# A change to a kernel

A Trainium2 kernel in raw Bass. Each change is traced through the code before it is run; then its result is given, and at the end why.

## The inputs

From the reference program:

~~~python
kernel_name = 'mk_flamingo_gated_d1_seqx_r2_7b05c7'
~~~

The reference program's inputs, by name, type and shape:

~~~text
x: float32 [4, 2048, 512]
ctx_1024: float32 [4, 154, 512]
g_xattn: float32 [1]
g_ffn: float32 [1]
L0_xattn_Wq: float32 [512, 512]
L0_xattn_bq: float32 [512]
L0_xattn_Wkv: float32 [1024, 512]
L0_xattn_bkv: float32 [1024]
L0_xattn_Wo: float32 [512, 512]
L0_xattn_bo: float32 [512]
L0_ffn_w1: float32 [2048, 512]
L0_ffn_b1: float32 [2048]
L0_ffn_w2: float32 [512, 2048]
L0_ffn_b2: float32 [512]
~~~

## The kernel

This version passes the check below. Parts that the changes do not touch are left out, as marked.

~~~python
from contextlib import ExitStack
import concourse.bass as bass
from concourse import mybir
F32 = mybir.dt.float32
F16 = mybir.dt.float16
F8 = mybir.dt.float8e4
U32 = mybir.dt.uint32
ALU = mybir.AluOpType
ACT = mybir.ActivationFunctionType
AX = mybir.AxisListType
ABSMAX = bass.bass_isa.ReduceOp.absmax
P = 128
C = 512
KT = C // P
NH, DH = 16, 32
GH = P // DH
HID = 2048
HT = HID // P
TILES = 4
CHUNK = TILES * P
DMA = 16
STACK = 3
HALF_COLS = CHUNK // 2
PASSES = ((0, 0), (0, 1), (1, 0))
XS = 256.0
LN_EPS = 1e-5
TINY = 1e-30
PROB_LOG = 4.1588830833596715
SHIFT = 2.0 ** 14
Q_LOG, K_LOG = 10, 12
W_LOG = 13
PERIOD = 28
XLOAD_AT = [-40, -38, -36, -34]
LN1_STAT_AT = [-33, -30, -27, -24]
LN1_APPLY_AT = [-32, -29, -26, -23]
XSPLIT_AT = [-31, -28, -25, -22]
XTURN_AT = [-30, -27, -24, -21]
Q_AT = [-12, -10, -8, -6]
STACK_OUT_AT = [-8, -4]
STACK_IN_AT = [-7, -3]
MAX_AT = [-10, -9, -8, -7, -6, -5, -4, -3, -2, -1, 2, 3, 4, 5, 10, 11]
SHIFT_AT = [-3, 11]
KBLK_AT = [-15]
KST_AT = [-16, -2]
VBLK_AT = [-24]
LEFT_AT = [0, 7, 14, 21]
MAIN_AT = [7 * m + 1 + h for m in range(KT) for h in range(GH)]
LEFT_AWAY_AT = [2, 9, 16, 23]
LEFT_BACK_AT = [3, 10, 17, 24]
VALUE_AT = [7, 14, 21, 28]
NORMAL_AT = [7, 8, 14, 15, 21, 22, 28, 29]
SPLIT_Y_AT = [9, 16, 23, 30]
RELOAD_AT = [28, 29, 30, 31]
RESID_AT = [30, 31, 32, 33]
O_AT = [33, 34, 35, 36]
LN2_AT = [34, 35, 36, 37]
X2TURN_AT = [35, 36, 37, 38]
HIDDEN_AT = [41, 42, 43, 45, 47, 49, 51, 52, 53, 54, 55, 56, 57, 58, 59, 60]
FFN_AT = [65, 66, 67, 68]
STORE_AT = [66, 67, 68, 69]
FIRST, LAST = -12, 70
MAX_OWN = {0: [-12, -11, -10, -9, -8, -7, -6, -5, -4, -3, -2, -1, 0, 1, 2, 3], 1: [18, 19, 20, 21, 22, 23, 24, 25, 27, 29, 30, 30, 33, 34, 38, 39]}
SHIFT_OWN = {0: [-4, 4], 1: [26, 42]}
LN1_STAT_OWN = {1: [-1, 1, 3, 5]}
LN1_APPLY_OWN = {1: [1, 4, 6, 7]}
XSPLIT_OWN = {1: [3, 7, 11, 11]}
XTURN_OWN = {1: [5, 10, 15, 15]}
Q_OWN = {1: [16, 17, 21, 27]}
STACK_OUT_OWN = {1: [19, 27]}
STACK_IN_OWN = {1: [21, 31]}
SPLIT_Y_OWN = {0: [12, 16, 25, 30]}
RELOAD_OWN = {0: [19, 23, 25, 28]}
RESID_OWN = {0: [27, 32, 33, 35]}
O_OWN = {0: [33, 35, 36, 37]}
LN2_OWN = {0: [35, 36, 37, 38]}
X2TURN_OWN = {0: [36, 39, 39, 39]}
KV_STEPS = {4: [-4, -4, -3, -2], 5: [-1, 1, 1, 2], 6: [3, 5, 5, 6], 7: [5, 5, 6, 7], 8: [8, 8, 9, 9], 9: [9, 10, 10, 11], 10: [11, 12, 12, 12], 11: [14, 15, 15, 16], 12: [18, 19, 19, 19]}
Q_STEPS = {2: [-12, -11, -10, -9], 3: [-8, -7, -6, -5]}
KSTACK_AT = {0: -12, 1: -11, 2: -10, 3: -9, 4: -8, 5: -7, 6: -6, 7: -5}
KEYS_OUT_AT = {0: 21}
GATE_AT = {0: -4}
BIAS_AT = {0: -3}
W1_SUM = {1: -9, 2: -7, 3: -2}
WQ_HI = {0: -8}
WQ_LO = {0: -1}
W_FOLD = {0: 1}
WO_HI = {0: 15}
WO_LO = {0: 18}
W1_HI = {0: 11, 1: 20, 2: 24, 3: 30}
W1_LO = {0: 13, 1: 26, 2: 26, 3: 38}
W2_LOAD = {0: 27, 1: 47, 2: 49, 3: 53}
W2_PART = {0: 43, 1: 49, 2: 52, 3: 56}
def build(nc, x, ctx_t, g_xattn, g_ffn, wq_t, bq, wk_t, bk, wv_t, bv, wo_t, bo, w1_t, b1, w2_t, b2, out):
    NB, NK = ctx_t.shape[2], ctx_t.shape[3]
    NCH = x.shape[0] // CHUNK
    CPB = NCH // NB
    LEFT = NK - P
    KW = P + DH
    HALF = NB // 2 * NK
    HK = 2 * NK
    x_dram = x.rearrange("(n p) d -> n p d", p=P)
    out_dram = out.rearrange("(n p) d -> n p d", p=P)
    with ExitStack() as es:
        def sb(name, shape, dt):
            return es.enter_context(nc.sbuf_tensor(name, shape, dt))
        def sem(name):
            return es.enter_context(nc.semaphore(name))
        w1 = sb("w1", [P, 4, 2, KT, C], F16)
        w2 = sb("w2", [P, HT, C], F8)
        wq = sb("wq", [P, 2, KT, C], F16)
        wo = sb("wo", [P, 2, KT, C], F16)
        kst = sb("kst", [P, 2, KT, NB * NK], F16)
        kcat = sb("kcat", [P, NH, KW], F16)
        kblk = sb("kblk", [P, KT, GH * NK], F16)
        vmain = sb("vmain", [P, NB, 2, C], F16)
        vleft = sb("vleft", [P, 2, C], F16)
        ones = sb("ones", [P, DH], F16)
        vstack = sb("vstack", [P, 2, C], F16)
        ones_stack = sb("ones_stack", [P, DH], F16)
        pstack = sb("pstack", [P, GH, CHUNK], F16)
        qstack = sb("qstack", [P, NH, CHUNK], F16)
        qparts = sb("qparts", [P, 2, KT, CHUNK], F16)
        resid = sb("resid", [P, 2, TILES, C], F32)
        xin = sb("xin", [P, TILES, C], F32)
        x16 = sb("x16", [P, 2, 2, C], F16)
        xT = sb("xT", [P, 2, KT, CHUNK], F16)
        late_a = sb("late_a", [P, 2048], F32)
        late_b = sb("late_b", [P, 2048], F32)
        pmain = sb("pmain", [P, GH, 2, CHUNK], F16)
        pleft = sb("pleft", [P, 2, CHUNK], F16)
        p32 = sb("p32", [P, 2, CHUNK], F32)
        y32 = sb("y32", [P, CHUNK], F32)
        yT = sb("yT", [P, 2, KT, CHUNK], F16)
        xn2 = sb("xn2", [P, C], F32)
        x2_16 = sb("x2_16", [P, 2, 2, C], F16)
        ffn16 = sb("ffn16", [P, C], F16)
        q32 = sb("q32", [P, CHUNK], F32)
        gbo = sb("gbo", [P, C], F32)
        bq2 = sb("bq2", [P, C], F16)
        smax = sb("smax", [P, 2, 2 * GH, TILES], F32)
        neg16 = sb("neg16", [P, 32], F16)
        negT = sb("negT", [P, 2, 32], F16)
        bns = sb("bns", [P, 2, 6], F32)
        mv1 = sb("mv1", [P, TILES, 2], F32)
        mv2 = sb("mv2", [P, TILES, 2], F32)
        rs1 = sb("rs1", [P, TILES, 2], F32)
        rs2 = sb("rs2", [P, TILES, 2], F32)
        minus_half = sb("minus_half", [P, 1], F32)
        prob_log = sb("prob_log", [P, 1], F32)
        bias_in = sb("bias_in", [P, 12], F32)
        b1_sb = sb("b1_sb", [P, HT], F32)
        gates = sb("gates", [P, 2], F32)
        bias_s = sb("bias_s", [P, 8], F32)
        mag = sb("mag", [P, 32], F32)
        fold_a = sb("fold_a", [P, 32], F32)
        fold_b = sb("fold_b", [P, 8], F32)
        sums = sb("sums", [P, 32], F32)
        amax = sb("amax", [P, 32], F32)
        pw = sb("pw", [P, 8], F32)
        rp = sb("rp", [P, 8], F32)
        ident = sb("ident", [P, P], F32)
        ident16 = sb("ident16", [P, P], F16)
        sc = sb("sc", [P, 16], F32)
        wsc = sb("wsc", [P, 4, 2], F32)
        q_rows = nc.dram_tensor("q_rows", (2, 2, P, 2, CHUNK), F16).ap()
        k_rows = nc.dram_tensor("k_rows", (2, P, KT, NB * NK), F16).ap()
        left_rows = nc.dram_tensor("left_rows", (2, P, 2, CHUNK), F16).ap()
        x2T = late_a[:].bitcast(F16).rearrange("p (a k t) -> p a k t", a=2, k=KT)
        hT = late_b[:].bitcast(F8).rearrange("p (j t) -> p j t", j=HT)
        resid_stage = [resid[:, n].rearrange("p t n -> p (t n)") for n in range(2)]
        w2_raw = w2[:].rearrange("p j n -> p (j n)").bitcast(F32)
        wq_raw = yT[:].rearrange("p a k t -> p (a k t)").bitcast(F32)
        wo_raw = resid_stage[1]
        w1_stage = [resid_stage[0], late_a[:], late_b[:], w2_raw]
        w2_stage = resid_stage[1]
        w1_flat = w1[:].rearrange("p q a k n -> p (q a k n)").bitcast(F32)
        WKV, CTX = KT * C, KT * NB * NK
        wk_raw, wv_raw = w1_flat[:, 0:WKV], w1_flat[:, WKV:2 * WKV]
        ctx_raw = w1_flat[:, 2 * WKV:2 * WKV + CTX]
        ctx_left = w1_flat[:, 2 * WKV + CTX:2 * WKV + CTX + KT * NB * LEFT]
        xT_raw = xT[:].rearrange("p a k t -> p (a k t)").bitcast(F32).rearrange("p (k t) -> p k t", k=KT)
        kv_stage = x2_16[:].rearrange("p t a n -> p (t a n)").bitcast(F32)
        bv32 = xn2[:]
        b2_raw = x16[:, 1].rearrange("p a n -> p (a n)").bitcast(F32)
        def bank(name):
            return es.enter_context(nc.psum_tensor(name, [P, 512], F32))
        m_ps = es.enter_context(nc.psum_tensor("m_ps", [P, 2, 512], F32))
        s_ps = [bank("s_ps0"), bank("s_ps1")]
        d_ps = bank("d_ps")
        y_ps = bank("y_ps")
        ring = [bank("ring0"), bank("ring1")]
        score_view = m_ps[:, :, 0:HK].rearrange("p a (h k) -> p a h k", h=2)
        x_in = [sem(f"x_in{t}") for t in range(TILES)]
        resid_in = [sem(f"resid_in{t}") for t in range(TILES)]
        stored = [sem(f"stored{t}") for t in range(TILES)]
        stack_in = [sem("stack_in0"), sem("stack_in1")]
        stack_out = [sem("stack_out0"), sem("stack_out1")]
        keys_out = sem("keys_out")
        shift_in = [sem("shift_in0"), sem("shift_in1")]
        xt_in = [sem("xt_in0"), sem("xt_in1")]
        x2t_in = [sem("x2t_in0"), sem("x2t_in1")]
        kblk_in, vstack_in = sem("kblk_in"), sem("vstack_in")
        left_away, left_back = sem("left_away"), sem("left_back")
        kcat_in = [sem("kcat_in0"), sem("kcat_in1")]
        ln1_bn, ln1_stats, ln1_var, ln1_rs, ln1_done = (sem("ln1_" + n) for n in ("bn", "stats", "var", "rs", "done"))
        ln2_bn, ln2_stats, ln2_var, ln2_rs, ln2_done = (sem("ln2_" + n) for n in ("bn", "stats", "var", "rs", "done"))
        x_hi_done, x_split = sem("x_hi_done"), sem("x_split")
        x2_hi_done, x2_split = sem("x2_hi_done"), sem("x2_split")
        q_done, q_moved, q_hi, q_lo = sem("q_done"), sem("q_moved"), sem("q_hi"), sem("q_lo")
        scored, maxed, negated, shifted = sem("scored"), sem("maxed"), sem("negated"), sem("shifted")
        lifted, exped, prob_lo = sem("lifted"), sem("exped"), sem("prob_lo")
        den_done, inverted = sem("den_done"), sem("inverted")
        valued, y_scaled, y_hi_done, y_lo_done = sem("valued"), sem("y_scaled"), sem("y_hi_done"), sem("y_lo_done")
        o_done, o_moved, resid_ready = sem("o_done"), sem("o_moved"), sem("resid_ready")
        hid_done, hid_moved = sem("hid_done"), sem("hid_moved")
        ffn_done, ffn_moved, out_ready = sem("ffn_done"), sem("ffn_moved"), sem("out_ready")
        w_in = {n: sem("in_" + n) for n in ("bias", "bv", "gates", "small", "ctx", "wq", "wk", "wv", "wo")}
        w1_in = [sem(f"w1_in{n}") for n in range(4)]
        w2_in = sem("w2_in")
        cleared, row_set, ident_zero = sem("cleared"), sem("row_set"), sem("ident_zero")
        kblk_set, kstacked, kcat_set, bias_set = sem("kblk_set"), sem("kstacked"), sem("kcat_set"), sem("bias_set")
        chain = sem("chain")
        ident_done, turned, turn_moved = sem("ident_done"), sem("turned"), sem("turn_moved")
        scaled, gate_done, left_ready, wq_hi, wq_ready = (
            sem("scaled"), sem("gate_done"), sem("left_ready"), sem("wq_hi"), sem("wq_ready"))
        kv_done, kv_moved, kv_hi, kv_lo = sem("kv_done"), sem("kv_moved"), sem("kv_hi"), sem("kv_lo")
        summed = sem("summed")
        wo_hi_done, wo_ready, w1_hi, w1_ready, w2_ready = (
            sem("wo_hi_done"), sem("wo_ready"), sem("w1_hi"), sem("w1_ready"), sem("w2_ready"))
        KV_JOBS = ([("k", m, 0) for m in range(KT)] + [("left", 0, 0), ("v", 0, 0)]
                   + [("k", m, 1) for m in range(KT)] + [("v", b, 0) for b in range(1, NB)])
        EARLY = KT + 2
        W1_ORDER = sorted(W1_HI, key=W1_HI.get)
        def run(stage_fn, at, b, own={}):
            for c, beats in own.items():
                for k, beat in enumerate(beats):
                    if beat == b:
                        stage_fn(c, k)
            for k, r in enumerate(at):
                c, rest = divmod(b - r, PERIOD)
                if rest == 0 and 0 <= c < NCH and c not in own:
                    stage_fn(c, k)
        def once(stage_fn, at, b):
            for n, beat in at.items():
                if beat == b:
                    stage_fn(n)
        def steps_of(table, stage_fn, b):
            for n, beats in table.items():
                for k, beat in enumerate(beats):
                    if beat == b:
                        stage_fn(n, k)
        def run_batch(stage_fn, at, b):
            for k, r in enumerate(at):
                c, rest = divmod(b - r, PERIOD)
                if rest == 0 and 0 < c < NCH and c % CPB == 0:
                    stage_fn(c // CPB, k)
        turn_bank = [s_ps[0][:], s_ps[1][:], m_ps[:, 0, :], m_ps[:, 1, :]]
        first_bank = {("kv", 0, 0): y_ps, ("kv", 0, 1): d_ps, ("q", 0, 0): s_ps[0], ("q", 0, 1): s_ps[1]}
        stack_bank = [y_ps, d_ps]
        ring_jobs = [("kv", 0, 2), ("kv", 0, 3), ("q", 0, 2), ("q", 0, 3)]
        for beat in range(FIRST, (NCH - 1) * PERIOD + LAST):
            steps_of(KV_STEPS, lambda n, k: ring_jobs.append(("kv", 0, n)) if k == 0 else None, beat)
            for kind, at, own in (("q", Q_AT, Q_OWN), ("o", O_AT, O_OWN), ("h", HIDDEN_AT, {}),
                                  ("f", FFN_AT, {})):
                run(lambda c, k: ring_jobs.append((kind, c, k)) if (kind, c) != ("q", 0) else None, at, beat, own)
        ring_place = {job: n for n, job in enumerate(ring_jobs)}
        def ring_bank(kind, c, k):
            if (kind, c, k) in first_bank:
                return first_bank[kind, c, k]
            return ring[ring_place[kind, c, k] % 2]
        def group(c, m):
            return c * KT + m
        def unit(c, m, u):
            return group(c, m) * (GH + 1) + u
        def q_stage(c, m):
            if c:
                return q32[:]
            return (p32[:, 0, :], p32[:, 1, :], q32[:], y32[:])[m]
        def kv32(n):
            return kv_stage[:, n % 2 * C:(n % 2 + 1) * C]
        def kv_parts(n):
            kind, m, h = KV_JOBS[n]
            if kind == "k":
                return [kst[:, a, m, h * HALF:(h + 1) * HALF] for a in range(2)], P, HALF
            if kind == "v":
                return [vmain[:, m, a, :] for a in range(2)], P, C
            return [vleft[0:NB * LEFT, a, :] for a in range(2)], NB * LEFT, C
        block = es.enter_context(nc.Block())
        @block.sync
        def _(sp):
            def x_load(c, t):
                if c == 1:
                    sp.wait_ge(turned, t + 1)
                elif c:
                    sp.wait_ge(x_split, (c - 2) * TILES + t + 1)
                sp.dma_start(xin[:, t, :], x_dram[c * TILES + t]).then_inc(x_in[t], DMA)
            def turn_x(c, t):
                if t == 0:
                    sp.wait_ge(q_done, c * KT)
                for part, split in enumerate((x_hi_done, x_split)):
                    sp.wait_ge(split, (c - 1) * TILES + t + 1)
                    sp.dma_start_transpose(xT[:, part, :, t * P:t * P + P], x16[:, t % 2, part, :]
                                           ).then_inc(xt_in[t % 2], DMA)
            def turn_x2(c, t):
                if t == 0 and c:
                    sp.wait_ge(hid_done, c * HT)
                if t == 0 and c == 0:
                    sp.wait_ge(w1_ready, W1_ORDER.index(1) + 1)
                for part, split in enumerate((x2_hi_done, x2_split)):
                    sp.wait_ge(split, c * TILES + t + 1)
                    sp.dma_start_transpose(x2T[:, part, :, t * P:t * P + P], x2_16[:, t % 2, part, :]
                                           ).then_inc(x2t_in[t % 2], DMA)
            def lifted_before(c, pair):
                if c:
                    sp.wait_ge(lifted, unit(c - 1, 2 * pair + 2, 0))
            def q_out(c, pair):
                sp.wait_ge(q_lo, c * KT + 2 * pair + 2)
                sp.dma_start(q_rows[pair].rearrange("a p m n -> p a m n"), qparts[:, :, 2 * pair:2 * pair + 2, :]
                             ).then_inc(stack_out[pair], DMA)
            def q_in(c, pair):
                sp.wait_ge(stack_out[pair], (c + 1) * DMA)
                lifted_before(c, pair)
                rows = q_rows[pair].rearrange("a (g d) m n -> a d m g n", g=GH)
                for r in range(STACK):
                    for m in range(2):
                        sp.dma_start(qstack[DH * r:DH * r + DH, 8 * pair + GH * m:8 * pair + GH * m + GH, :],
                                     rows[r // 2, :, m]).then_inc(stack_in[pair], DMA)
            def shift_row(c, pair):
                sp.wait_ge(shifted, 2 * c + pair + 1)
                lifted_before(c, pair)
                row = qstack[96:97, 8 * pair:8 * pair + 8, :].rearrange("o h (t a i) -> o a (h t) i", t=TILES, a=4)
                for a in range(4):
                    sp.dma_start(row[:, a], negT[32 * a:32 * a + 32, pair, :]).then_inc(shift_in[pair], DMA)
            def keys_diagonal(b, k):
                sp.wait_ge(scored, b * CPB * 16)
                if b == 2:
                    sp.wait_ge(kv_lo, EARLY + KT)
                for h in range(GH):
                    sp.dma_start(kblk[DH * h:DH * h + DH, :, h * NK:(h + 1) * NK],
                                 kst[DH * h:DH * h + DH, 0, :, b * NK:(b + 1) * NK]).then_inc(kblk_in, DMA)
            def keys_out_all(n):
                sp.wait_ge(kv_lo, EARLY + KT)
                sp.dma_start(k_rows.rearrange("a p m k -> p a m k"), kst[:]).then_inc(keys_out, DMA)
            def keys_stacked(b, pair):
                sp.wait_ge(keys_out, DMA)
                lifted_before(b * CPB, pair)
                rows = k_rows.rearrange("a (g d) m k -> a d m g k", g=GH)
                for r in range(STACK):
                    for m in range(2):
                        sp.dma_start(kcat[DH * r:DH * r + DH, 8 * pair + GH * m:8 * pair + GH * m + GH, 0:NK],
                                     rows[r % 2, :, 2 * pair + m, :, b * NK:(b + 1) * NK]).then_inc(kcat_in[pair], DMA)
            def values_stacked(b, k):
                if b > 1:
                    sp.wait_ge(valued, (b - 1) * CPB * KT)
                if b == 0:
                    sp.wait_ge(kv_lo, KT + 1)
                for r in range(STACK):
                    sp.dma_start(vstack[DH * r:DH * r + LEFT, b % 2, :], vleft[LEFT * b:LEFT * b + LEFT, r // 2, :]
                                 ).then_inc(vstack_in, DMA)
            def left_out(c, m):
                g = group(c, m)
                sp.wait_ge(prob_lo, unit(c, m, 0) + 1)
                if g >= 2:
                    sp.wait_ge(left_back, (g - 1) * STACK * DMA)
                sp.dma_start(left_rows[g % 2], pleft[:]).then_inc(left_away, DMA)
            def left_in(c, m):
                g = group(c, m)
                sp.wait_ge(left_away, (g + 1) * DMA)
                if g:
                    sp.wait_ge(valued, g)
                rows = left_rows[g % 2].rearrange("(h k) a n -> a k h n", h=GH)
                for r in range(STACK):
                    sp.dma_start(pstack[DH * r:DH * r + DH], rows[r % 2]).then_inc(left_back, DMA)
            def reload(c, t):
                if c >= 2:
                    sp.wait_ge(stored[t], (c - 1) * DMA)
                elif t == 0 and c:
                    sp.wait_ge(w2_ready, 4)
                elif t == 0:
                    sp.wait_ge(w1_ready, W1_ORDER.index(0) + 1)
                sp.dma_start(resid[:, c % 2, t, :], x_dram[c * TILES + t]).then_inc(resid_in[t], DMA)
            def store(c, t):
                sp.wait_ge(out_ready, c * TILES + t + 1)
                sp.dma_start(out_dram[c * TILES + t], resid[:, c % 2, t, :]).then_inc(stored[t], DMA)
            def w1_load(n):
                sp.dma_start(w1_stage[n], w1_t[:, n].rearrange("p k n -> p (k n)")).then_inc(w1_in[n], DMA)
            def w2_load(n):
                if n:
                    sp.wait_ge(w2_ready, n)
                else:
                    sp.wait_ge(wo_ready, 1)
                sp.dma_start(w2_stage, w2_t[:, 4 * n:4 * n + 4].rearrange("p k n -> p (k n)")).then_inc(w2_in, DMA)
# ... lines 393 to 415 left out
            q_in(0, 0)
            for beat in range(FIRST, (NCH - 1) * PERIOD + LAST):
                if beat == KV_STEPS[4][3]:
                    values_stacked(0, 0)
# ... lines 420 to 433 left out
                run_batch(keys_stacked, KST_AT, beat)
                run(store, STORE_AT, beat)
                once(w2_load, W2_LOAD, beat)
            for t in range(TILES):
                sp.wait_ge(stored[t], NCH * DMA)
        @block.tensor
        def _(pe):
            def product(dst, lhs, rhs, n_k):
                for k in range(n_k):
                    for p, (a, b) in enumerate(PASSES):
                        last = pe.matmul(dst, lhs(a, k), rhs(b, k), start=(k == 0 and p == 0),
                                         stop=(k == n_k - 1 and p == 2))
                return last
            def ring_free(kind, c, k):
                if (kind, c, k) in first_bank or ring_place[kind, c, k] < 2:
                    return
                place = ring_place[kind, c, k]
                before, c0, k0 = ring_jobs[place - 2]
                if before == "q":
                    pe.wait_ge(q_moved, c0 * KT + k0 + 1)
                elif before == "o":
                    pe.wait_ge(o_moved, c0 * TILES + k0 + 1)
                elif before == "h":
                    pe.wait_ge(hid_moved, c0 * HT + k0 + 1)
                elif before == "f":
                    pe.wait_ge(ffn_moved, c0 * TILES + k0 + 1)
                else:
                    pe.wait_ge(kv_moved, k0 + 1)
            def turn(t):
                if t == 0:
                    pe.wait_ge(ident_done, 1)
                pe.wait_ge(ln1_done, t + 1)
                for k in range(KT):
                    last = pe.transpose(turn_bank[t][:, k * P:k * P + P], xin[:, t, k * P:k * P + P], ident[:])
                last.then_inc(turned, 1)
            def keys_values(n, k):
                kind, m, h = KV_JOBS[n]
                if k == 0:
                    if n == 0:
                        pe.wait_ge(w_in["ctx"], DMA)
                        pe.wait_ge(w_in["wk"], DMA)
                    if n == KT:
                        pe.wait_ge(w_in["wv"], DMA)
                        pe.wait_ge(left_ready, 1)
                    ring_free("kv", 0, n)
                dst = ring_bank("kv", 0, n)
                if kind == "k":
                    cols = k * NB * NK + h * HALF
                    last = pe.matmul(dst[:, 0:HALF], wk_raw[:, k * C + m * P:k * C + m * P + P],
                                     ctx_raw[:, cols:cols + HALF], start=(k == 0), stop=(k == KT - 1))
                elif kind == "v":
                    cols = k * NB * NK + m * NK
                    last = pe.matmul(dst[:], ctx_raw[:, cols:cols + P], wv_raw[:, k * C:k * C + C],
                                     start=(k == 0), stop=(k == KT - 1))
                else:
                    last = pe.matmul(dst[0:NB * LEFT, :], ctx_left[:, k * NB * LEFT:(k + 1) * NB * LEFT],
                                     wv_raw[:, k * C:k * C + C], start=(k == 0), stop=(k == KT - 1))
                if k == KT - 1:
                    last.then_inc(kv_done, 1)
            def first_query(m, k):
                if m == 0 and k == 0:
                    pe.wait_ge(w_in["wq"], DMA)
                    pe.wait_ge(turn_moved, TILES)
                if k == 0:
                    ring_free("q", 0, m)
                last = pe.matmul(ring_bank("q", 0, m)[:], wq_raw[:, k * C + m * P:k * C + m * P + P],
                                 xT_raw[:, k, :], start=(k == 0), stop=(k == KT - 1))
                if k == KT - 1:
                    last.then_inc(q_done, 1)
            def stack_keys(n):
                pair, g = divmod(n, GH)
                if n == 0:
                    pe.wait_ge(row_set, 3)
                    pe.wait_ge(cleared, 1)
                if g == 0:
                    pe.wait_ge(kv_lo, 2 * pair + 2)
                if n >= 2:
                    pe.wait_ge(kcat_set, n - 1)
                for r in range(STACK):
                    last = pe.matmul(stack_bank[n % 2][DH * r:DH * r + DH, 0:HK], ident16[:, DH * g:DH * g + DH],
                                     kst[:, r % 2, 2 * pair:2 * pair + 2, 0:NK], start=True, stop=True)
                last.then_inc(kstacked, 1)
            def query(c, m):
                ring_free("q", c, m)
                if m == 0:
                    for landed in xt_in:
                        pe.wait_ge(landed, c * TILES * DMA)
                if m == 0 and c == 1:
                    pe.wait_ge(wq_ready, 1)
                product(ring_bank("q", c, m)[:], lambda a, k: wq[:, a, k, m * P:m * P + P],
                        lambda b, k: xT[:, b, k, :], KT).then_inc(q_done, 1)
            def rank(c, u):
                m, t = divmod(u, TILES)
                pe.wait_ge(q_hi, c * KT + m + 1)
                if c + u:
                    pe.wait_ge(maxed, c * 16 + u)
                else:
                    pe.wait_ge(turn_moved, TILES)
                if u == 0 and c < CPB:
                    pe.wait_ge(kblk_set, GH)
                elif u == 0:
                    pe.wait_ge(kblk_in, c // CPB * GH * DMA)
                for half in range(2):
                    last = pe.matmul(m_ps[:, half, 0:HK], qparts[:, 0, m, t * P:t * P + P],
                                     kblk[:, m, half * HK:(half + 1) * HK], start=True, stop=True)
                last.then_inc(scored, 1)
            def lift_ready(c, m, u):
                n = unit(c, m, u)
                if n >= 2:
                    pe.wait_ge(exped, n - 1)
                else:
                    pe.wait_ge(q_moved, n + 1)
                if m % 2 == 0 and u == 0:
                    pe.wait_ge(stack_in[m // 2], (c + 1) * 2 * STACK * DMA)
                    pe.wait_ge(shift_in[m // 2], (c + 1) * 4 * DMA)
                    if c < CPB:
                        pe.wait_ge(kcat_set, (m // 2 + 1) * GH)
                    else:
                        pe.wait_ge(kcat_in[m // 2], c // CPB * 2 * STACK * DMA)
            def lift_left(c, m):
                lift_ready(c, m, 0)
                dst = s_ps[unit(c, m, 0) % 2]
                for h in range(GH):
                    last = pe.matmul(dst[DH * h:DH * h + DH, :], kcat[0:97, GH * m + h, P:KW],
                                     qstack[0:97, GH * m + h, :], start=True, stop=True)
                last.then_inc(lifted, 1)
            def lift_main(c, k):
                m, h = divmod(k, GH)
                lift_ready(c, m, 1 + h)
                pe.matmul(s_ps[unit(c, m, 1 + h) % 2][:], kcat[0:97, GH * m + h, 0:P],
                          qstack[0:97, GH * m + h, :], start=True, stop=True).then_inc(lifted, 1)
            def value(c, m):
                g, b = group(c, m), c // CPB
                pe.wait_ge(prob_lo, unit(c, m, GH) + 1)
                if g:
                    pe.wait_ge(inverted, 2 * g)
                if m == 0:
                    pe.wait_ge(vstack_in, (b + 1) * STACK * DMA)
                    pe.wait_ge(kv_lo, EARLY if b == 0 else len(KV_JOBS))
                if g == 0:
                    pe.wait_ge(kcat_set, 2 * GH)
                    pe.wait_ge(cleared, 1)
                pe.wait_ge(left_back, (g + 1) * STACK * DMA)
                for part in range(2):
                    for h in range(GH):
                        pe.matmul(d_ps[DH * h:DH * h + DH, :], ones[:], pmain[:, h, part, :],
                                  start=(part == 0), stop=False)
                for h in range(GH):
                    last = pe.matmul(d_ps[DH * h:DH * h + DH, :], ones_stack[0:96, :], pstack[0:96, h, :],
                                     start=False, stop=True)
                last.then_inc(den_done, 1)
                if g:
                    pe.wait_ge(y_scaled, 2 * g)
                for p, (a, q) in enumerate(PASSES):
                    for h in range(GH):
                        head = GH * m + h
                        pe.matmul(y_ps[DH * h:DH * h + DH, :], vmain[:, b, a, DH * head:DH * head + DH],
                                  pmain[:, h, q, :], start=(p == 0), stop=False)
                for h in range(GH):
                    head = GH * m + h
                    last = pe.matmul(y_ps[DH * h:DH * h + DH, :], vstack[0:96, b % 2, DH * head:DH * head + DH],
                                     pstack[0:96, h, :], start=False, stop=True)
                last.then_inc(valued, 1)
            def project(c, t):
                if t == 0:
                    pe.wait_ge(y_lo_done, (c + 1) * KT)
                    if c == 0:
                        pe.wait_ge(wo_ready, 1)
                ring_free("o", c, t)
                product(ring_bank("o", c, t)[:], lambda a, k: yT[:, a, k, t * P:t * P + P],
                        lambda b, k: wo[:, b, k, :], KT).then_inc(o_done, 1)
            def hidden(c, j):
                if j == 0:
                    for landed in x2t_in:
                        pe.wait_ge(landed, (c + 1) * TILES * DMA)
                if c == 0 and j % 4 == 0:
                    pe.wait_ge(w1_ready, W1_ORDER.index(j // 4) + 1)
                ring_free("h", c, j)
                product(ring_bank("h", c, j)[:], lambda a, k: w1[:, j // 4, a, k, j % 4 * P:j % 4 * P + P],
                        lambda b, k: x2T[:, b, k, :], KT).then_inc(hid_done, 1)
            def ffn_out(c, t):
                if t == 0:
                    pe.wait_ge(hid_moved, (c + 1) * HT)
                    if c == 0:
                        pe.wait_ge(w2_ready, 4)
                ring_free("f", c, t)
                for j in range(HT):
                    last = pe.matmul(ring_bank("f", c, t)[:], hT[:, j, t * P:t * P + P], w2[:, j, :],
                                     start=(j == 0), stop=(j == HT - 1))
                last.then_inc(ffn_done, 1)
            for t in range(TILES):
                turn(t)
            for n in range(KT):
                for k in range(KT):
                    keys_values(n, k)
            for m in range(2):
                for k in range(KT):
                    first_query(m, k)
            for beat in range(FIRST, (NCH - 1) * PERIOD + LAST):
                run(lift_left, LEFT_AT, beat)
                run(value, VALUE_AT, beat)
                run(lift_main, MAIN_AT, beat)
                run(rank, MAX_AT, beat, MAX_OWN)
                once(stack_keys, KSTACK_AT, beat)
                steps_of(Q_STEPS, first_query, beat)
                steps_of(KV_STEPS, keys_values, beat)
                run(lambda c, m: query(c, m) if c else None, Q_AT, beat, Q_OWN)
                run(project, O_AT, beat, O_OWN)
                run(hidden, HIDDEN_AT, beat)
                run(ffn_out, FFN_AT, beat)
        @block.scalar
        def _(act):
            def flat(ap):
                return ap.rearrange("p k n -> p (k n)")
            def keys_values(n):
                act.wait_ge(kv_moved, n + 1)
                parts, rows, cols = kv_parts(n)
                nc.scalar.copy(parts[0], kv32(n)[0:rows, 0:cols]).then_inc(kv_hi, 1)
            def move_turned(t):
                act.wait_ge(turned, t + 1)
                nc.scalar.copy(xT_raw[:, :, t * P:t * P + P], turn_bank[t].rearrange("p (k t) -> p k t", k=KT)
                               ).then_inc(turn_moved, 1)
            def wq_hi_part(n):
                act.wait_ge(scaled, 1)
                nc.scalar.activation(flat(wq[:, 0]), wq_raw, ACT.Identity, scale=sc[:, 2:3]).then_inc(wq_hi, 1)
            def magnitudes(n):
                act.wait_ge(w_in["wo"] if n == 4 else w1_in[n], DMA)
                if n < 4:
                    act.wait_ge(summed, n + 1)
                nc.scalar.activation(flat(wo[:, 1]), wo_raw if n == 4 else w1_stage[n], ACT.Abs,
                                     accum_out=sums[:, n:n + 1]).then_inc(summed, 1)
            def w1_hi_part(n):
                act.wait_ge(scaled, 2)
                act.wait_ge(kv_done, len(KV_JOBS) if n else EARLY + KT)
                nc.scalar.activation(flat(w1[:, n, 0]), w1_stage[n], ACT.Identity, scale=wsc[:, n, 0:1]
                                     ).then_inc(w1_hi, 1)
            def stack_keys(n):
                pair, g = divmod(n, GH)
                act.wait_ge(kstacked, n + 1)
                nc.scalar.copy(kcat[0:96, 8 * pair + g:8 * pair + 8:GH, 0:NK],
                               stack_bank[n % 2][0:96, 0:HK].rearrange("p (h k) -> p h k", h=2)).then_inc(kcat_set, 1)
            def gate(n):
                act.wait_ge(w_in["gates"], 2 * DMA)
                nc.scalar.activation(sc[:, 8:10], gates[:], ACT.Tanh).then_inc(gate_done, 1)
            def w2_part(n):
                act.wait_ge(w2_in, (n + 1) * DMA)
                if n == 0:
                    act.wait_ge(w1_ready, 4)
                nc.scalar.activation(w2[:, 4 * n:4 * n + 4, :].rearrange("p k n -> p (k n)"),
                                     w2_stage, ACT.Copy, saturate=False).then_inc(w2_ready, 1)
            def wo_hi(n):
                act.wait_ge(scaled, 2)
                nc.scalar.activation(flat(wo[:, 0]), wo_raw, ACT.Identity, scale=sc[:, 10:11]).then_inc(wo_hi_done, 1)
            def exps(c, m, u, dst):
                n = unit(c, m, u)
                act.wait_ge(lifted, n + 1)
                nc.scalar.activation(dst, s_ps[n % 2][:], ACT.Exp, bias=prob_log[:, 0:1], scale=sc[:, 7:8])
                if n >= 2:
                    act.wait_ge(prob_lo, n - 1)
                nc.scalar.activation(p32[:, n % 2, :], s_ps[n % 2][:], ACT.Exp, bias=prob_log[:, 0:1],
                                     scale=sc[:, 7:8]).then_inc(exped, 1)
            def exp_left(c, m):
                if group(c, m):
                    act.wait_ge(left_away, group(c, m) * DMA)
                exps(c, m, 0, pleft[:, 0, :])
            def exp_main(c, k):
                m, h = divmod(k, GH)
                if group(c, m):
                    act.wait_ge(valued, group(c, m))
                exps(c, m, 1 + h, pmain[:, h, 0, :])
            def relu(c, j):
                act.wait_ge(hid_done, c * HT + j + 1)
                if j == 0:
                    if c:
                        act.wait_ge(ffn_done, c * TILES)
                    else:
                        act.wait_ge(w1_ready, W1_ORDER.index(2) + 1)
                        act.wait_ge(w_in["small"], 3 * DMA)
                nc.scalar.activation(hT[:, j, :], ring_bank("h", c, j)[:], ACT.Relu, bias=b1_sb[:, j:j + 1],
                                     scale=wsc[:, j // 4, 1:2], saturate=False).then_inc(hid_moved, 1)
            def x_hi(c, t):
                act.wait_ge(ln1_done, c * TILES + t + 1)
                if (c - 1) * 2 + t // 2:
                    act.wait_ge(xt_in[t % 2], ((c - 1) * 2 + t // 2) * 2 * DMA)
                elif t == 1:
                    act.wait_ge(bias_set, 2)
                nc.scalar.copy(x16[:, t % 2, 0, :], xin[:, t, :]).then_inc(x_hi_done, 1)
            def x2_hi(c, t):
                act.wait_ge(ln2_done, c * TILES + t + 1)
                if c * 2 + t // 2:
                    act.wait_ge(x2t_in[t % 2], (c * 2 + t // 2) * 2 * DMA)
                else:
                    act.wait_ge(kv_lo, len(KV_JOBS))
                nc.scalar.copy(x2_16[:, t % 2, 0, :], xn2[:]).then_inc(x2_hi_done, 1)
            def query_hi(c, m):
                act.wait_ge(q_moved, c * KT + m + 1)
                if c:
                    act.wait_ge(scored, (c - 1) * 16 + 4 * m + 4)
                    act.wait_ge(stack_in[m // 2], c * 2 * STACK * DMA)
                nc.scalar.copy(qparts[:, 0, m, :], q_stage(c, m)).then_inc(q_hi, 1)
            def y_hi(c, m):
                act.wait_ge(y_scaled, 2 * group(c, m) + 2)
                if m == 0 and c:
                    act.wait_ge(o_done, c * TILES)
                elif m == 0:
                    act.wait_ge(wq_ready, 1)
                    act.wait_ge(q_done, KT)
                nc.scalar.copy(yT[:, 0, m, :], y32[:]).then_inc(y_hi_done, 1)
            act.wait_ge(row_set, 2)
            nc.scalar.activation(kcat[96:97, :, 0:NK], minus_half[96:97, 0:1].to_broadcast([1, NH, NK]), ACT.Copy,
                                 scale=-2.0 * SHIFT).then_inc(row_set, 1)
            for t in range(TILES):
                move_turned(t)
            act.wait_ge(cleared, 1)
            magnitudes(4)
            magnitudes(0)
            for n in range(KT):
                keys_values(n)
            for m in range(2):
                query_hi(0, m)
            for beat in range(FIRST, (NCH - 1) * PERIOD + LAST):
                run(exp_left, LEFT_AT, beat)
                run(exp_main, MAIN_AT, beat)
                run(y_hi, SPLIT_Y_AT, beat, SPLIT_Y_OWN)
                run(x2_hi, LN2_AT, beat, LN2_OWN)
                steps_of(KV_STEPS, lambda n, k: keys_values(n) if k == KT - 1 else None, beat - 1)
                run(lambda c, m: query_hi(c, m) if c else None, Q_AT, beat, Q_OWN)
                run(relu, HIDDEN_AT, beat)
                run(lambda c, t: x_hi(c, t) if c else None, XSPLIT_AT, beat, XSPLIT_OWN)
                once(stack_keys, KSTACK_AT, beat)
                steps_of(Q_STEPS, lambda m, k: query_hi(0, m) if k == KT - 1 else None, beat - 1)
                once(wq_hi_part, WQ_HI, beat)
                once(gate, GATE_AT, beat)
                once(magnitudes, W1_SUM, beat)
                once(wo_hi, WO_HI, beat)
                once(w1_hi_part, W1_HI, beat)
                once(w2_part, W2_PART, beat)
        @block.vector
        def _(dve):
            steps = [0]
            def link(ins):
                steps[0] += 1
                ins.then_inc(chain, 1)
                dve.wait_ge(chain, steps[0])
            def magnitude(col, src):
                link(nc.vector.tensor_reduce(mag[:, col:col + 1], src, AX.X, ALU.max, apply_absolute_value=True))
            def fold(columns):
                link(nc.vector.transpose(fold_a[:], columns[:]))
                link(nc.vector.tensor_reduce(fold_b[:, 0:1], fold_a[:], AX.X, ALU.max))
                for q in range(1, GH):
                    last = nc.vector.tensor_copy(fold_b[0:DH, q:q + 1], fold_b[DH * q:DH * q + DH, 0:1])
                link(last)
                link(nc.vector.tensor_reduce(fold_b[0:DH, 4:5], fold_b[0:DH, 0:GH], AX.X, ALU.max))
                for q in range(GH):
                    last = nc.vector.tensor_copy(fold_a[DH * q:DH * q + DH, :], fold_b[0:DH, 4:5].to_broadcast([DH, 32]))
                link(last)
                link(nc.vector.transpose(amax[:], fold_a[:]))
            def powers(dst, rdst, src):
                link(nc.vector.tensor_scalar(dst, src, TINY, None, ALU.max))
                link(nc.vector.tensor_scalar(dst.bitcast(U32), dst.bitcast(U32), 0x7F800000, None,
                                             ALU.bitwise_and))
                link(nc.vector.reciprocal(rdst, dst))
            def lo_of(src, hi, dst, scale, hi_sem, n, done):
                dve.wait_ge(hi_sem, n)
                nc.vector.scalar_tensor_tensor(dst, src, scale, hi, ALU.mult, ALU.subtract).then_inc(done, 1)
            def flat(ap):
                return ap.rearrange("p k n -> p (k n)")
            def first_scales():
                nc.vector.tensor_copy(amax[:, 12:13], amax[:, 0:1])
                link(nc.vector.tensor_tensor(amax[:, 8:10], amax[:, 2:6:3], amax[:, 3:7:3], ALU.max))
                link(nc.vector.tensor_tensor(amax[:, 1:2], amax[:, 1:2], amax[:, 8:9], ALU.mult))
                link(nc.vector.scalar_tensor_tensor(amax[:, 13:15], amax[:, 0:2], float(C), amax[:, 4:10:5],
                                                    ALU.mult, ALU.add))
                powers(pw[:, 0:3], rp[:, 0:3], amax[:, 12:15])
                nc.vector.tensor_scalar(sc[:, 3:4], rp[:, 2:3], 2.0 ** K_LOG, None, ALU.mult)
                nc.vector.tensor_scalar(sc[:, 2:3], rp[:, 0:1], 2.0 ** 7, None, ALU.mult)
                nc.vector.scalar_tensor_tensor(sc[:, 6:7], rp[:, 1:2], 2.0 ** (Q_LOG - 7) / XS, pw[:, 0:1],
                                               ALU.mult, ALU.mult)
                nc.vector.scalar_tensor_tensor(sc[:, 7:8], pw[:, 1:2], 2.0 ** (-Q_LOG - K_LOG) * DH ** -0.5,
                                               pw[:, 2:3], ALU.mult, ALU.mult)
                nc.vector.tensor_scalar(sc[:, 5:6], rp[:, 1:2], 2.0 ** Q_LOG / XS, None, ALU.mult)
                link(nc.vector.tensor_scalar(sc[:, 4:5], rp[:, 1:2], 2.0 ** Q_LOG, None, ALU.mult))
                nc.vector.tensor_scalar(bias_s[:, 4:8], bias_in[:, 4:8], sc[:, 3:4], None, ALU.mult)
                nc.vector.tensor_scalar(bias_s[:, 0:4], bias_in[:, 0:4], sc[:, 4:5], None, ALU.mult
                                        ).then_inc(scaled, 1)
                dve.wait_ge(scaled, 1)
            def value_bias(n):
                dve.wait_ge(w_in["bv"], DMA)
                link(nc.vector.tensor_scalar(bv32, bv32, sc[:, 3:4], None, ALU.mult))
            def first_blocks():
                dve.wait_ge(kv_hi, KT)
                dve.wait_ge(cleared, 1)
                for h in range(GH):
                    nc.vector.tensor_copy(kblk[DH * h:DH * h + DH, :, h * NK:(h + 1) * NK],
                                          kst[DH * h:DH * h + DH, 0, :, 0:NK]).then_inc(kblk_set, 1)
# ... lines 829 to 852 left out
            def wq_lo(n):
                lo_of(wq_raw, flat(wq[:, 0]), flat(wq[:, 1]), sc[:, 2:3], wq_hi, 1, wq_ready)
            def wo_lo(n):
                lo_of(wo_raw, flat(wo[:, 0]), flat(wo[:, 1]), sc[:, 10:11], wo_hi_done, 1, wo_ready)
            def w1_lo_part(n):
                lo_of(w1_stage[n], flat(w1[:, n, 0]), flat(w1[:, n, 1]), wsc[:, n, 0:1],
                      w1_hi, W1_ORDER.index(n) + 1, w1_ready)
            def row_max(c, u):
                m, t = divmod(u, TILES)
                dve.wait_ge(scored, c * 16 + u + 1)
                heads = slice(m % 2 * GH, m % 2 * GH + GH)
                nc.vector.tensor_reduce(smax[:, m // 2, heads, t].rearrange("p (a h) -> p a h", a=2), score_view,
                                        AX.X, ALU.max).then_inc(maxed, 1)
# ... lines 866 to 874 left out
            def normalise(c, k):
                m, half = divmod(k, 2)
                g, cols = group(c, m), slice(half * HALF_COLS, (half + 1) * HALF_COLS)
                if half == 0:
# ... lines 879 to 881 left out
                    else:
                        dve.wait_ge(q_lo, KT)
                nc.vector.reciprocal(y32[:, cols], d_ps[:, cols]).then_inc(inverted, 1)
                dve.wait_ge(inverted, 2 * g + half + 1)
                dve.wait_ge(valued, g + 1)
                nc.vector.tensor_tensor(y32[:, cols], y_ps[:, cols], y32[:, cols], ALU.mult).then_inc(y_scaled, 1)
# ... lines 888 to 896 left out
            def query_out(c, m):
                dve.wait_ge(q_done, c * KT + m + 1)
                if c:
                    dve.wait_ge(q_lo, c * KT + m)
                nc.vector.tensor_scalar(q_stage(c, m), ring_bank("q", c, m)[:], sc[:, 6:7] if c else sc[:, 5:6],
                                        bias_s[:, m:m + 1], ALU.mult, ALU.add).then_inc(q_moved, 1)
            def statistics(src, n, mv, own, done, count):
                if count > 1:
                    dve.wait_ge(done, count - 1)
                nc.vector.bn_stats(bns[:, n, :], src).then_inc(own, 1)
                dve.wait_ge(own, count)
                nc.vector.bn_aggr(mv, bns[:, n, :]).then_inc(done, 1)
            def ln1_stat(c, t):
                dve.wait_ge(x_in[t], (c + 1) * DMA)
                statistics(xin[:, t, :], 0, mv1[:, t, :], ln1_bn, ln1_stats, c * TILES + t + 1)
            def ln1_apply(c, t):
                dve.wait_ge(ln1_rs, c * TILES + t + 1)
                nc.vector.tensor_scalar(xin[:, t, :], xin[:, t, :], mv1[:, t, 0:1], rs1[:, t, 1:2],
                                        ALU.subtract, ALU.mult).then_inc(ln1_done, 1)
            def residual(c, t):
                dve.wait_ge(o_done, c * TILES + t + 1)
                dve.wait_ge(resid_ready, c * TILES + t + 1)
                tile_ = resid[:, c % 2, t, :]
                nc.vector.scalar_tensor_tensor(tile_, ring_bank("o", c, t)[:], sc[:, 11:12], tile_, ALU.mult, ALU.add
                                               ).then_inc(o_moved, 1)
                dve.wait_ge(o_moved, c * TILES + t + 1)
                statistics(tile_, 1, mv2[:, t, :], ln2_bn, ln2_stats, c * TILES + t + 1)
            def ln2_apply(c, t):
                dve.wait_ge(ln2_rs, c * TILES + t + 1)
                if c + t:
                    dve.wait_ge(x2_split, c * TILES + t)
                nc.vector.tensor_scalar(xn2[:], resid[:, c % 2, t, :], mv2[:, t, 0:1], rs2[:, t, 1:2],
                                        ALU.subtract, ALU.mult).then_inc(ln2_done, 1)
# ... lines 930 to 947 left out
            link(nc.vector.tensor_reduce(mag[:, 4:7], bias_in[:].rearrange("p (n k) -> p n k", n=3), AX.X, ALU.max,
                                         apply_absolute_value=True))
            fold(mag)
            first_scales()
# ... lines 952 to 955 left out
            query_out(0, 1)
            for beat in range(FIRST, (NCH - 1) * PERIOD + LAST):
                run(row_max, MAX_AT, beat, MAX_OWN)
                run(shift, SHIFT_AT, beat, SHIFT_OWN)
# ... lines 960 to 974 left out
        def _(pool):
            def keys_values(n):
                pool.wait_ge(kv_hi, n + 1)
                parts, rows, cols = kv_parts(n)
                nc.gpsimd.tensor_tensor(parts[1], kv32(n)[0:rows, 0:cols], parts[0], ALU.subtract).then_inc(kv_lo, 1)
            def probs(c, m, u, part):
                n = unit(c, m, u)
                pool.wait_ge(exped, n + 1)
                nc.gpsimd.tensor_tensor(part[:, 1, :], p32[:, n % 2, :], part[:, 0, :], ALU.subtract
                                        ).then_inc(prob_lo, 1)
            def probs_left(c, m):
                probs(c, m, 0, pleft[:])
            def probs_main(c, k):
                m, h = divmod(k, GH)
                probs(c, m, 1 + h, pmain[:, h])
            def query_lo(c, m):
                pool.wait_ge(q_hi, c * KT + m + 1)
                nc.gpsimd.tensor_tensor(qparts[:, 1, m, :], q_stage(c, m), qparts[:, 0, m, :], ALU.subtract
                                        ).then_inc(q_lo, 1)
            def y_lo(c, m):
                pool.wait_ge(y_hi_done, group(c, m) + 1)
                nc.gpsimd.tensor_tensor(yT[:, 1, m, :], y32[:], yT[:, 0, m, :], ALU.subtract).then_inc(y_lo_done, 1)
            def x_lo(c, t):
                pool.wait_ge(x_hi_done, (c - 1) * TILES + t + 1)
                nc.gpsimd.tensor_tensor(x16[:, t % 2, 1, :], xin[:, t, :], x16[:, t % 2, 0, :], ALU.subtract
                                        ).then_inc(x_split, 1)
            def x2_lo(c, t):
                pool.wait_ge(x2_hi_done, c * TILES + t + 1)
                nc.gpsimd.tensor_tensor(x2_16[:, t % 2, 1, :], xn2[:], x2_16[:, t % 2, 0, :], ALU.subtract
                                        ).then_inc(x2_split, 1)
            def add_bias(c, t):
                pool.wait_ge(resid_in[t], (c + 1) * DMA)
                tile_ = resid[:, c % 2, t, :]
                nc.gpsimd.tensor_tensor(tile_, tile_, gbo[:], ALU.add).then_inc(resid_ready, 1)
            def inverse_deviation(mv, rs, own, done, count):
                nc.gpsimd.tensor_scalar(rs[:, 0:1], mv[:, 1:2], LN_EPS, XS ** -2, ALU.add, ALU.mult
                                        ).then_inc(own, 1)
                pool.wait_ge(own, count)
                nc.gpsimd.tensor_tensor(rs[:, 1:2], rs[:, 0:1], minus_half[:], ALU.pow).then_inc(done, 1)
            def ln1_inverse(c, t):
                pool.wait_ge(ln1_stats, c * TILES + t + 1)
                inverse_deviation(mv1[:, t, :], rs1[:, t, :], ln1_var, ln1_rs, c * TILES + t + 1)
            def ln2_inverse(c, t):
                pool.wait_ge(ln2_stats, c * TILES + t + 1)
                inverse_deviation(mv2[:, t, :], rs2[:, t, :], ln2_var, ln2_rs, c * TILES + t + 1)
            def late_biases(n):
                pool.wait_ge(w_in["small"], 3 * DMA)
                pool.wait_ge(gate_done, 1)
                nc.gpsimd.tensor_scalar(gbo[:], gbo[:], sc[:, 8:9], None, ALU.mult).then_inc(bias_set, 1)
                nc.gpsimd.tensor_copy(bq2[:], b2_raw).then_inc(bias_set, 1)
# ... lines 1025 to 1033 left out
            pool.wait_ge(ident_done, 1)
            nc.gpsimd.tensor_copy(ident16[:], ident[:])
            pool.wait_ge(w_in["ctx"], DMA)
            nc.gpsimd.tensor_copy(ctx_left.rearrange("p (k b n) -> p k b n", k=KT, b=NB),
# ... lines 1038 to 1042 left out
            for m in range(2):
                query_lo(0, m)
            for beat in range(FIRST, (NCH - 1) * PERIOD + LAST):
                run(probs_left, LEFT_AT, beat)
                run(probs_main, MAIN_AT, beat)
# ... lines 1048 to 1057 left out
def kernel(x, ctx_1024, g_xattn, g_ffn, L0_xattn_Wq, L0_xattn_bq, L0_xattn_Wkv, L0_xattn_bkv, L0_xattn_Wo,
# ... lines 1059 to 1062 left out
    def by_rows(w):
        w = np.asarray(w).T
        return np.ascontiguousarray(w.reshape(-1, P, w.shape[1]).transpose(1, 0, 2))
    def by_feature(b):
        return np.ascontiguousarray(np.asarray(b).reshape(-1, P).T)
    x = np.asarray(x)
    B, S, D = x.shape
# ... lines 1070 to 1089 left out
    args = {n: nc.dram_tensor("in_" + n, a.shape, mybir.dt.from_np(a.dtype), kind="ExternalInput").ap()
            for n, a in arrays.items()}
    out = nc.dram_tensor("out_x", (B * S, D), F32, kind="ExternalOutput").ap()
    build(nc, out=out, **args)
    r = run_bass_kernel_spmd(nc, [{"in_" + n: a for n, a in arrays.items()}], core_ids=[0])
    return r.results[0]["out_x"].reshape(B, S, D)
~~~

## The check

Each version is built for the chip and then run in the instruction-level simulator with its race detector on. The run must end, and the outputs must be finite and agree with the reference within bounds. A version can fail by a data race, a semaphore race, a deadlock, NaN or inf, wrong values, a read of memory that it has not written, or a refusal by the build. The simulator fills memory that was never written with NaN and refuses most reads of bytes that still belong to an earlier tile. The race detector takes semaphore waits and drains, with what follows from them, as order. Queue order serves between TensorE's matmuls and transposes, except in the row-tile case below; on another engine it does not order a compute instruction's write after an earlier compute instruction's read, whatever the distance. It also counts as data races, when nothing orders them, two engines on one PSUM bank and 32-partition quadrant, reads included; two matmuls from different row tiles of one tiling mode into one bank and quadrant; and two Pool instructions in which different Q7 cores both read or both write the same 16 partitions, the cores being counted from each operand's start partition. A wait on an engine's compute instruction covers its earlier compute instructions. Most reads of SBUF or PSUM bytes last written under another tensor's name are refused, padding included.

## Change 1, to the kernel above

~~~diff
--- before.py
+++ after.py
@@ -78,6 +78,7 @@
 Q_STEPS = {2: [-12, -11, -10, -9], 3: [-8, -7, -6, -5]}
 KSTACK_AT = {0: -12, 1: -11, 2: -10, 3: -9, 4: -8, 5: -7, 6: -6, 7: -5}
 KEYS_OUT_AT = {0: 21}
+BUSY_AT = {1: 35, 3: 22, 24: 12, 25: 12, 27: 8, 30: 20, 33: 30, 38: 45, 41: 75}
 GATE_AT = {0: -4}
 BIAS_AT = {0: -3}
 W1_SUM = {1: -9, 2: -7, 3: -2}
@@ -621,6 +622,16 @@
                     last = pe.matmul(ring_bank("f", c, t)[:], hT[:, j, t * P:t * P + P], w2[:, j, :],
                                      start=(j == 0), stop=(j == HT - 1))
                 last.then_inc(ffn_done, 1)
+            def keep_busy(beat):
+                if beat not in BUSY_AT:
+                    return
+                valued_before = sum(c * PERIOD + r <= beat for c in range(2) for r in VALUE_AT)
+                if valued_before:
+                    pe.wait_ge(inverted, 2 * valued_before)
+                else:
+                    pe.wait_ge(kcat_set, 2 * GH)
+                for n in range(BUSY_AT[beat]):
+                    pe.matmul(d_ps[:, 0:P], ident16[:], ident16[:], start=True, stop=True)
             for t in range(TILES):
                 turn(t)
             for n in range(KT):
@@ -633,6 +644,7 @@
                 run(lift_left, LEFT_AT, beat)
                 run(value, VALUE_AT, beat)
                 run(lift_main, MAIN_AT, beat)
+                keep_busy(beat)
                 run(rank, MAX_AT, beat, MAX_OWN)
                 once(stack_keys, KSTACK_AT, beat)
                 steps_of(Q_STEPS, first_query, beat)
~~~

### Trace

1. The diff, in order.
   - Hunk 1 adds the table `BUSY_AT`: beats 1, 3, 22, 24, 25, 27, 30, 33, 38, 41, with counts of matmuls.
   - Hunk 2 adds `keep_busy` on the tensor queue. It waits on `inverted` or `kcat_set`, then writes `d_ps[:, 0:P]` from `ident16`.
   - Hunk 3 calls it after `lift_main` and before `rank` in each beat.

2. Operands. `ident16` is [128, 128] F16, so lhsT and rhs both have K=128 and the output is [128, 128] fp32, which is 512 bytes of one 2 KiB bank. Pool writes `ident16` early, and `stack_keys` already reads it behind `cleared`. The first new use is at beat 1, after all eight `stack_keys` (beats -12 to -5) on the same queue. The operands are legal and written.

3. Can the matmuls at beats 1 and 3 meet a reader of `d_ps`? `valued_before` is 0 because the first value beat is 7. The wait is `kcat_set` 8, and ScalarE's eight `stack_keys` copies give exactly 8. The last of them, n=7 at beat -5, reads `d_ps`. The earlier user ("kv", 0, 1) is covered through `kv_lo` before the stack matmuls. `value` with g == 0 comes later with its own `start=True`, which rewrites all 512 columns. Nothing is left unordered here.

4. Does the filler disturb a denominator sum? All `d_ps` matmuls of `value` are issued in one call, and `keep_busy` never falls between them. The Trainium skill's PSUM page says `first_mm` clears bits over the bank and written quadrants; the filler clears only between completed groups, and the next group clears again. A completed denominator is read only by `reciprocal`, which increments `inverted`, so `2 * valued_before` covers both halves. The memory side holds.

5. The same wait must also be reachable. At beat 22, values at 7, 14 and 21 are counted for c=0, while c=1 starts at 35. So `valued_before` = 3 and the wait is `inverted` >= 6. `normalise(0, k)` increments once per half: k=0..5 at `NORMAL_AT` 7, 8, 14, 15, 21, 22. The sixth increment is k=5 (m=2, half 1), scheduled at beat 22 itself.

6. What stands before that normalise on VectorE? The loop body opens with `run(row_max, MAX_AT, beat, MAX_OWN)` and then `run(shift, ...)`. The call of `normalise` is in left-out lines, but no printed line of the loop precedes `row_max`, so within beat 22 it comes after. `MAX_OWN[1]` is 18, 19, 20, 21, 22, ..., so beat 22 holds u=4. `row_max(1, 4)` does `dve.wait_ge(scored, c * 16 + u + 1)`, which is 21.

7. Who raises `scored` to 21? Chunk 0's ranks occupy beats -12 to 3 and give 16. Chunk 1's ranks at 18, 19, 20 and 21 give 17 to 20. The 21st is `rank(1, 4)` at beat 22. On the tensor queue the order in that beat is `lift_left`, `value`, `lift_main`, `keep_busy`, `rank`, so `rank(1, 4)` sits behind `inverted` >= 6.

8. The cycle: the tensor queue waits for `inverted` 6. VectorE must pass `row_max(1, 4)` before the sixth reciprocal, and that needs `scored` 21. That increment is behind the tensor wait. Each queue is in order at its waits, so neither moves. Is there another incrementer? `inverted` is raised only in `normalise` and `scored` only in `rank`, among the printed lines.

9. Did the kernel before the change have a similar wait? `value(0, 3)` at beat 28 waits for `inverted` 6, and `value(0, 2)` at 21 waits for 4, met at beat 15. Those leave at least one whole beat after the needed half, so the first kernel has no such loop.

10. Remaining beats. 24, 25 and 27 still ask for 6, whose normalise is in an earlier beat. 30 and 33 count four values and ask for 8, given at beat 29. 38 and 41 count five and ask for 10, given at 28 + 8 = 36. Taken alone these are reachable; only beat 22 asks for a half from its own beat.

11. Weighing. The new writes to `d_ps` are ordered against its readers, and values are not altered. The beat 22 wait closes a cycle on every schedule, with real counts 6 and 21. The one dependence on unseen text is the normalise call at its table's beat, which could come no earlier in the body than `row_max`. The forecast is a deadlock.

Verdict before the run: it deadlocks (chance of passing: 4 in 100).

### Result

The version passed the check. It also gave the right result on a Trainium2 chip.

## Why change 1 passed

A near version failed with a data race:

~~~text
PsumBankConflict: PSUM bank conflict (core 0): DVE READ(m_ps) and the earlier PE WRITE(m_ps) both use PSUM bank 0, partitions 0-31, and nothing orders them: the earlier instruction is PE instruction #128 and engine DVE is only synchronized with PE instructions through #107.
Prior Instruction I-2267 :  PE Matmult out=[dt.float32@m_ps_set+308:[[1024, 128], [1, 128]]] in=[dt.float16@ident16_set:[[128, 128], [1, 128]], dt.float16@ident16_set:[[128, 128], [1, 128]]] start_tensor_calc=True stop_tensor_calc=True tile_size=(128, 128) tile_position=(0, 0) 
[cut]
~~~

From that version to this one:

~~~diff
--- before.py
+++ after.py
@@ -79,5 +79,5 @@
 KSTACK_AT = {0: -12, 1: -11, 2: -10, 3: -9, 4: -8, 5: -7, 6: -6, 7: -5}
 KEYS_OUT_AT = {0: 21}
-BUSY_AT = {1: 35, 3: 22, 24: 12, 25: 12, 27: 8, 29: 20, 30: 15, 33: 30, 38: 45, 41: 75}
+BUSY_AT = {1: 35, 3: 22, 24: 12, 25: 12, 27: 8, 30: 20, 33: 30, 38: 45, 41: 75}
 GATE_AT = {0: -4}
 BIAS_AT = {0: -3}
@@ -624,6 +624,13 @@
                 last.then_inc(ffn_done, 1)
             def keep_busy(beat):
-                for n in range(BUSY_AT.get(beat, 0)):
-                    pe.matmul(m_ps[:, 0, HK:HK + P], ident16[:], ident16[:], start=True, stop=True)
+                if beat not in BUSY_AT:
+                    return
+                valued_before = sum(c * PERIOD + r <= beat for c in range(2) for r in VALUE_AT)
+                if valued_before:
+                    pe.wait_ge(inverted, 2 * valued_before)
+                else:
+                    pe.wait_ge(kcat_set, 2 * GH)
+                for n in range(BUSY_AT[beat]):
+                    pe.matmul(d_ps[:, 0:P], ident16[:], ident16[:], start=True, stop=True)
             for t in range(TILES):
                 turn(t)
~~~

The riskiest point is the bank that receives the extra matmuls. The near version wrote `m_ps[:, 0, HK:HK + P]`, columns that `score_view` skips, but in the bank of half 0, which `row_max` reads. `rank` waits on `maxed`; `keep_busy` runs before `rank` with no wait of its own, so the previous beat's `row_max` may still be reading. The message shows this: the write at `m_ps_set+308` is PE instruction #128, DVE is synchronized only through #107, and bank 0, partitions 0-31 is shared. The reader is likely `row_max`; disjoint columns do not help. The deciding rule, one bank and quadrant for two engines, comes from the message and the Trainium skill's PSUM page.

This version writes `d_ps[:, 0:P]`. The early move of ("kv", 0, 1) out of `d_ps` is closed by the `kv_lo` wait before the stack matmuls, as step 3 says. The other readers in the printed code are ScalarE's `stack_keys` copies, closed by `pe.wait_ge(kcat_set, 2 * GH)`, and the `reciprocal` in `normalise`, closed by `pe.wait_ge(inverted, 2 * valued_before)`.

The new waits are reachable too. Beats 24, 25 and 27 ask for 6, scheduled by beat 22. Beats 30 and 33 ask for 8, scheduled by 29. Beats 38 and 41 ask for 10, scheduled by 36. Key 29 is gone. Kept, it would ask for the eighth increment in its own beat, while `row_max(1, 9)` waits for a `rank` queued behind it: likely a deadlock, not run.

The trace in hindsight. Step 1 is the false step. It lists beat 22 among the keys, but the table reads `BUSY_AT = {1: 35, 3: 22, 24: 12, ...}`: 22 is the number of matmuls at beat 3. There are nine keys, not ten. `if beat not in BUSY_AT: return` makes `keep_busy(22)` do nothing, so the tensor queue reaches `rank(1, 4)` without the wait that steps 5 to 8 build on.

The cycle in those steps is sound reasoning about a call that does not exist. Step 10 repeats the error by saying that beat 22 asks for a half from its own beat. Its counts for the real keys are right, and they already show each required half in an earlier beat. Reading the dictionary as key and value pairs would have settled it before the run. Steps 3 and 4 did close the memory risk on `d_ps` with the right lines. Step 11's "on every schedule" rested on the misread key.

To carry over. When filler matmuls with waits are scheduled from a beat table, separate its keys from its counts, then check for each key that the awaited increment is due in an earlier beat and that every reader of the target PSUM bank, not just of the columns written, is covered.
